# A change to a kernel

A Trainium2 kernel in raw Bass. Each change is traced through the code before it is run; then its result is given, and at the end why.

## The inputs

From the reference program:

~~~python
kernel_name = 'mk_adj_resnorm_d4_adj_r2_e2d566'
~~~

The reference program's inputs, by name, type and shape:

~~~text
x: float32 [4096, 128]
adj: float32 [4096, 4096]
L0_gnn_W_in: float32 [128, 128]
L0_gnn_W_out: float32 [128, 128]
L1_gnn_t: float32 [1]
L1_gnn_alpha: float32 [1]
L1_gnn_W: float32 [128, 128]
L1_gnn_b: float32 [128]
L2_gnn_W0: float32 [3, 128, 128]
L2_gnn_b0: float32 [128]
L2_gnn_W1: float32 [3, 128, 128]
L2_gnn_b1: float32 [128]
L3_gnn_beta1: float32 [1]
L3_gnn_beta2: float32 [1]
~~~

## The kernel

This version passes the check below. Parts that the changes do not touch are left out, as marked.

~~~python
import concourse.bass as bass
from concourse import mybir
from contextlib import ExitStack
def build_gnn_stack(nc, x, adj, w_in, w_out, alpha, w1t, b1, w2a, b2a, w2b, b2b, beta1, beta2, out):
    fp32 = mybir.dt.float32
    fp32r = mybir.dt.float32r
    ALU = mybir.AluOpType
    ACT = mybir.ActivationFunctionType
    AX = mybir.AxisListType
    P = 128
    N, D = x.shape
    NT = N // P
    Q = 32
    NA = P // Q
    RANGE = N // NA
    CH = 512
    NCH = N // CH
    TPC = CH // P
    GR = CH // Q
    NU = 8
    QC = RANGE // NU
    SETS = QC // Q
    TILE = SETS * CH
    ORDER = (0, 2, 1, 4, 3, 6, 5, 7)
    LR = 4
    SR = 4
    HR = 2
    WR = 2
    FR = 4
    OC = N // 2
    OT = 2
    NO = NT // OT
    EPS = 1e-5
    NEG = -1e9
    LEAK = 0.3
    NORM_MIN2 = 1e-24
    KINDS = ["in", "l1", "cheb1", "cheb2", "cheb1", "cheb2f"]
    RES_PASSES = [1, 5]
    AGG_DVE = [1, 3, 5]
    X_PASSES = [0, 1, 3, 5]
    LN_PASSES = [0, 1, 5]
    ELU_PASSES = [3, 5]
    FOLD_PASSES = [0, 1, 2, 3, 4]
    def nth(passes, p, k):
        return NCH * passes.index(p) + k
    ctx = ExitStack()
    with ctx:
        def sb(name, shape, dt=fp32):
            return ctx.enter_context(nc.sbuf_tensor(name, shape, dt))
        def sem(name):
            return ctx.enter_context(nc.semaphore(name))
        sc = sb("sc", [P, 3])
# ... lines 53 to 60 left out
        with nc.sbuf_tensor("ring", [P, FR, N], fp32) as ring:
# ... lines 62 to 65 left out
        with ExitStack() as passes_ctx:
            def sb_a(name, shape, dt=fp32):
                return passes_ctx.enter_context(nc.sbuf_tensor(name, shape, dt))
            xt = sb_a("xt", [P, N])
            t1t = sb_a("t1t", [P, N])
            with nc.sbuf_tensor("tring", [P, SR, SETS, CH], fp32) as tring:
                pass
            low_ring = sb_a("low_ring", [P, SR, SETS, CH], fp32r)
            with nc.sbuf_tensor("x_first", [P, 2, NT, D], fp32) as x_first:
# ... lines 75 to 119 left out
        x1_d = nc.dram_tensor("x1_d", [N, D], fp32, kind="Internal").ap()
        x2_d = nc.dram_tensor("x2_d", [N, D], fp32, kind="Internal").ap()
        x3_d = nc.dram_tensor("x3_d", [N, D], fp32, kind="Internal").ap()
        h_d = nc.dram_tensor("h_d", [N, D], fp32, kind="Internal").ap()
        hk_d = nc.dram_tensor("hk_d", [P, N], fp32, kind="Internal").ap()
        psum = ctx.enter_context(nc.psum_tensor("psum", [P, 8, CH], fp32))
        tflat = tring[:, :, :, :].rearrange("p a b c -> p (a b c)")
        out_s = tflat[:, 0:OC]
        col_s = tflat[:, OC:2 * OC]
        junk = tflat[:, 2 * OC:3 * OC]
        res = t1t[:, :].rearrange("p (t d) -> p t d", d=D)
        x0 = xt[:, :].rearrange("p (t d) -> p t d", d=D)
        xn = res
        x_folded = x_first[:, 1]
        def split_tile(u):
            return tring[:, u // 2 % SR]
        def low_tile(u):
            return low_ring[:, u // 2 % SR]
        def high_tile(u):
            return high_ring[:, u // 2 % HR]
        def whole_tile(u):
            return whole_ring[:, u // 2 % WR]
        loaded = [sem(f"loaded{i}") for i in range(FR)]
        consts = sem("consts")
        carried = sem("carried")
        x_in = sem("x_in")
        ident_ready = sem("ident_ready")
        o_pe = sem("o_pe")
        o_act = sem("o_act")
        o_dve = sem("o_dve")
        o_copied = sem("o_copied")
        o_mm = sem("o_mm")
        o_res = sem("o_res")
        dve_step = sem("dve_step")
        pool_step = sem("pool_step")
        transposed = sem("transposed")
# ... lines 156 to 221 left out
        def pairs(eng, body):
            body(0, 0)
            body(1, 1)
            with eng.Fori(1, NCH // 2) as m:
                body(m * 2, 0)
                body(m * 2 + 1, 1)
        def before(passes, p, k):
            whole = NCH * len([q for q in passes if q < p])
            return whole + k if p in passes else whole
        def wait_apart(eng, semaphore, value):
            eng.wait_ge(semaphore, value)
            eng.sem_inc(carried, 1)
        def wait_some(eng, semaphore, value):
            if not (isinstance(value, int) and value <= 0):
                eng.wait_ge(semaphore, value)
        def attention(eng, step):
            for tt in range(4):
                step(0, tt, True, tt >= 2, False)
            with eng.Fori(1, NT // 4 - 1) as g:
                for tt in range(4):
                    step(g, tt, True, True, True)
            for tt in range(4):
                step(NT // 4 - 1, tt, True, True, True)
            for tt in range(4):
                step(NT // 4, tt, False, tt < 2, True)
        def next_tile(g, tt):
            return (g, tt + 1) if tt < 3 else (g + 1, 0)
        def pt_cut(w, tt):
            return (slice(None), slice(4 * w, 4 * w + 4), slice(tt % 2 * P, (tt % 2 + 1) * P))
        def row(ap):
            return ap.rearrange("p a d -> p (a d)")
        class Steps:
            def __init__(self, eng, semaphore, base):
                self.eng, self.semaphore, self.base, self.n = eng, semaphore, base, 0
            def inc(self, instruction):
                instruction.then_inc(self.semaphore, 1)
                self.n += 1
            def wait(self):
                self.eng.wait_ge(self.semaphore, self.base + self.n)
        block = ctx.enter_context(nc.Block())
        @block.sync
        def _(sp):
            for sweep in range(2):
                for n in range(NO):
                    sp.wait_ge(o_pe, sweep * NO + n + 1)
                    sp.wait_ge(o_act, sweep * (OT * NO) + OT * (n + 1))
                    sp.wait_ge(o_dve, sweep * NO + n + 1)
                    src = adj[n * OT * P:(n + 1) * OT * P, sweep * OC:(sweep + 1) * OC]
                    sp.dma_start(ring[:, n % FR, :].rearrange("p (t c) -> p t c", t=OT),
                                 src.rearrange("(t p) c -> p t c", p=P)).then_inc(loaded[n % FR], 16)
            sp.wait_ge(o_pe, 2 * NO + FR)
            sp.wait_ge(o_act, OT * (2 * NO + FR))
            sp.wait_ge(o_dve, 2 * NO + FR)
            for p in range(6):
                with sp.Fori(0, NCH // 2) as m:
                    for kk in range(2):
                        for i in range(NU):
                            wait_apart(sp, transposed, m * (2 * NU) + (NU * (NCH * p + kk) + i + 1))
                            for a in range(NA):
                                c0 = RANGE * a + QC * ORDER[i]
                                src = adj[bass.ds(m * (2 * CH) + kk * CH, CH), c0:c0 + QC]
                                dst = load_ring[Q * a:Q * (a + 1), i % LR, :].rearrange("p (g c) -> p g c", c=QC)
                                sp.dma_start(dst, src.rearrange("(g q) c -> q g c", q=Q))\
                                  .then_inc(loaded[i % LR], 16)
                        if p in RES_PASSES:
                            sp.wait_ge(x_stored, 16 * NCH * (RES_PASSES.index(p) + 1))
                            wait_apart(sp, xr_used, m * 2 + (nth(RES_PASSES, p, kk) + 1))
                            x_d = x1_d if p == 1 else x2_d
                            sp.dma_start(xr[:, kk], x_d[bass.ds(m * (2 * CH) + kk * CH, CH), :]
                                         .rearrange("(t p) d -> p t d", p=P)).then_inc(xr_in[kk], 16)
            sp.wait_ge(mm_done, NU * NCH * 6 + NU)
            for layer in range(2):
                if layer == 1:
                    sp.wait_ge(pv_done, NT // 2)
                    sp.wait_ge(hk_stored, 16 * (NT // 2))
                    sp.dma_start(xt[:, :], hk_d).then_inc(h_loaded[0], 16)
                    sp.wait_ge(h_stored, 16 * (NT // 2))
                    sp.dma_start(xn[:, :, :], h_d.rearrange("(t p) d -> p t d", p=P)).then_inc(h_loaded[1], 16)
                with sp.Fori(0, NT // 4) as g:
                    for tt in range(4):
                        for q in range(4):
                            wait_apart(sp, tp_done, g * 32 + (8 * NT * layer + 8 * tt + 2 * q + 2))
                            cut = slice(q * 2 * CH, (q + 1) * 2 * CH)
                            sp.dma_start(ring[:, tt, cut], adj[bass.ds(g * 4 * P + tt * P, P), cut])\
                              .then_inc(a_loaded[tt][q], 16)
        N_CONSTS = 11
        LOADS_O = 2 * NO // FR * 16
        @block.tensor
        def _(pe):
# ... lines 311 to 313 left out
            pe.sem_inc(o_mm, 1)
            pe.sem_inc(ot_ready, 1)
            pe.sem_inc(tp_done, 8 * FR)
            pe.wait_ge(consts, 16 * N_CONSTS)
            pe.wait_ge(x_in, 16 * (1 + NA))
            pe.wait_ge(ident_ready, 4)
            with pe.Fori(0, 2) as sweep:
                pe.wait_ge(o_res, sweep + 1)
                for n in range(NO):
                    pe.wait_ge(loaded[n % FR], sweep * (LOADS_O // 2) + 16 * (n // FR + 1))
                    tile = ring[:, n % FR, :].rearrange("p (t c) -> p t c", t=OT)
                    for t in range(OT):
                        for c in range(OC // CH):
                            last = nc.tensor.matmul(psum[:, c, :], x0[:, n * OT + t, :],
                                                    tile[:, t, c * CH:(c + 1) * CH],
                                                    start=(n + t == 0), stop=(n == NO - 1 and t == OT - 1))
                    last.then_inc(o_pe, 1)
                pe.wait_ge(o_copied, sweep * 2 + 2)
                for t in range(NT // 2):
                    nc.tensor.matmul(psum[:, t // TPC, t % TPC * D:(t % TPC + 1) * D],
                                     out_s[:, t * P:(t + 1) * P], w_out_s[:, :], start=True, stop=True)
                for t in range(NT // 2):
                    last = nc.tensor.matmul(psum[:, 4, t:t + 1], col_s[:, t * P:(t + 1) * P], ones[:, :],
                                            start=True, stop=True)
                last.then_inc(o_mm, 1)
            pe.wait_ge(o_res, 3)
            pe.wait_ge(x_split, 4)
            pe.wait_ge(x_whole, 16 * 4 * NA)
            def multiply(p, k, parity, u):
                kk, t = divmod(u, TPC)
                if u % 2 == 0:
                    pe.wait_ge(low_made, k * (NU // 2) + (NU // 2 * NCH * p + u // 2 + 1))
                    high, low = high_tile(u), low_tile(u)
                else:
                    pe.wait_ge(transposed, k * NU + (NU * NCH * p + ORDER.index(u) + 1 + LR))
                    whole = whole_tile(u)
                for s in range(SETS):
                    start, stop = u + s == 0, (u == NU - 1 and s == SETS - 1)
                    if u % 2 == 0:
                        x_high_part, x_low_part = (xp[:, p % 2, kk, s, t // 2, i, :] for i in range(2))
                        nc.tensor.matmul(psum[:, parity, :], x_high_part, high[:, s, :], start=start, stop=stop)
                        nc.tensor.matmul(psum[:, parity, :], x_high_part, low[:, s, :], start=False, stop=stop)
                        last = nc.tensor.matmul(psum[:, parity, :], x_low_part, high[:, s, :],
                                                start=False, stop=stop)
                    else:
                        last = nc.tensor.matmul(psum[:, parity, :], xw[:, p % 2, kk, s, t // 2, :],
                                                whole[:, s, :], start=start, stop=stop)
                last.then_inc(mm_done, 1)
            def pass_steps(p):
                kind = KINDS[p]
                def rows(k):
                    pe.wait_ge(agg_act, NCH * p + k + 1)
                    if p in AGG_DVE:
                        pe.wait_ge(agg_dve, nth(AGG_DVE, p, 0) + k + 1)
                    pe.wait_ge(y_used, NCH * p + k + 1)
                    for t in range(TPC):
                        o = psum[:, 2, t * D:(t + 1) * D]
                        cut = slice(t * P, (t + 1) * P)
                        if kind == "in":
                            last = nc.tensor.matmul(o, agg_s[:, cut], w_in_s[:, :], start=True, stop=True)
                        elif kind == "l1":
                            last = nc.tensor.matmul(o, agg_s[:, cut], w1_s[:, :], start=True, stop=True)
                        elif kind == "cheb1":
                            last = nc.tensor.transpose(o, agg_s[:, cut], ident[:, :])
                        else:
                            w = w2_s[:, (p - 3) // 2]
                            nc.tensor.matmul(o, st0[:, cut], w[:, 0, :], start=True, stop=False)
                            nc.tensor.matmul(o, st1[:, cut], w[:, 1, :], start=False, stop=False)
                            last = nc.tensor.matmul(o, agg_s[:, cut], w[:, 2, :], start=False, stop=True)
                    last.then_inc(y_ready, 1)
                def columns(k):
                    if p not in X_PASSES:
                        return
                    if p == 5:
                        pe.wait_ge(ns_ready, k + 1)
                    else:
                        pe.wait_ge(ys_ready, NCH * p + k + 1)
                    pe.wait_ge(xt_done, before(X_PASSES, p, k) + 1)
                    for t in range(TPC):
                        src = ns[:, t, :] if p == 5 else ys[:, t, :]
                        last = nc.tensor.transpose(psum[:, 3, t * P:(t + 1) * P], src, ident[:, :])
                    last.then_inc(x_ready, 1)
                return rows, columns
# ... lines 397 to 400 left out
                def chunk(k, parity):
                    first = isinstance(k, int) and k == 0
                    for u in range(NU):
                        if first and p > 0 and u % TPC == 0:
                            pe.wait_ge(folded[u // TPC], NA * 16 * (NCH // 2) * p)
                            pe.wait_ge(folded_whole[u // TPC], NA * 16 * (NCH // 2) * p)
                        multiply(p, k, parity, u)
                        if u == 1 and not first:
                            rows(k - 1)
                        if u == 1 and first and p > 0:
                            last_rows(NCH - 1)
                        if u == TPC - 1 and first and p > 0:
                            last_columns(NCH - 1)
                    if not first:
                        columns(k - 1)
# ... lines 416 to 418 left out
            for layer in range(2):
# ... lines 420 to 422 left out
                BLOCKS = ({0: 3, 2: 4, 4: 5, 6: 6, 7: 7}, {2: 0, 4: 1, 6: 2})
                def product(block):
                    for u in range(4 * block, 4 * block + 4):
                        for v, probs in ((v_h, pt_h), (v_h, pt_l), (v_l, pt_h)):
                            last = nc.tensor.matmul(psum[:, 6, 0:PT2], v[:, u, :], probs[:, u, :],
                                                    start=(u == 0 and v is v_h and probs is pt_h),
                                                    stop=(u == NT - 1 and v is v_l))
                    if block == 7:
                        last.then_inc(pv_done, 1)
                def step(g, tt, scores, back, ends):
                    if scores:
                        pe.wait_ge(ql_ready, g * 4 + (R0 + tt + 1))
                    for q in range(4):
# ... lines 436 to 449 left out
                        for w in (2 * q, 2 * q + 1):
# ... lines 451 to 464 left out
                            if ends and tt % 2 and w == 1:
                                G = g * 2 + (tt // 2 - 2)
# ... lines 467 to 482 left out
        SWEEP_STEPS = NO * OT + 4
        POST_STEPS = {"in": 2, "l1": 3, "cheb1": 0, "cheb2": 1, "cheb2f": 6}
        H_STEPS = (3, 6)
        @block.vector
        def _(ve):
# ... lines 488 to 491 left out
            ve.sem_inc(y_used, 1)
            ve.sem_inc(s_masked, 2)
            ve.sem_inc(ev_low, 2)
            ve.wait_ge(x_in, 16 * (1 + NA))
            ve.wait_ge(consts, 16 * N_CONSTS)
            deg_c = psum[:, 4, 0:NT // 2]
            with ve.Fori(0, 2) as sweep:
                steps = Steps(ve, dve_step, sweep * SWEEP_STEPS)
                acc = psum[:, 4:8, :].rearrange("p b c -> p (b c)")
                for n in range(NO):
                    ve.wait_ge(loaded[n % FR], sweep * (LOADS_O // 2) + 16 * (n // FR + 1))
                    tile = ring[:, n % FR, :].rearrange("p (t c) -> p t c", t=OT)
                    for t in range(OT):
                        if n + t == 0:
                            ins = nc.vector.tensor_copy(acc, tile[:, t, :])
                        else:
                            steps.wait()
                            ins = nc.vector.tensor_tensor(acc, acc, tile[:, t, :], ALU.add)
                        steps.inc(ins)
                    steps.wait()
                    ve.sem_inc(o_dve, 1)
                ve.wait_ge(o_mm, sweep + 2)
                half = slice(0, NT // 2)
                steps.inc(nc.vector.tensor_scalar(tmp_a[:, half], deg_c, 0.0, None, ALU.is_gt))
                steps.wait()
                steps.inc(nc.vector.tensor_tensor(tmp_b[:, half], deg_c, tmp_a[:, half], ALU.mult))
                steps.wait()
                steps.inc(nc.vector.scalar_tensor_tensor(tmp_b[:, half], tmp_b[:, half], 1.0, tmp_a[:, half],
                                                         ALU.add, ALU.subtract))
                steps.wait()
                steps.inc(nc.vector.reciprocal(inv_c[:, :], tmp_b[:, half]))
                steps.wait()
                for t in range(NT // 2):
                    node_tile = bass.ds(sweep * (NT // 2) + t, 1)
                    last = nc.vector.scalar_tensor_tensor(
                        row(res[:, node_tile, :]), psum[:, t // TPC, t % TPC * D:(t % TPC + 1) * D],
                        inv_c[:, t:t + 1], row(x0[:, node_tile, :]), ALU.mult, ALU.add)
                last.then_inc(o_res, 1)
            steps = Steps(ve, dve_step, 2 * SWEEP_STEPS)
            ve.wait_ge(o_act, OT * (2 * NO + FR))
            ve.wait_ge(o_res, 3)
            deg = rowp[:, 0, :]
            steps.inc(nc.vector.tensor_tensor(deg, rowp[:, 0, :], rowp[:, 1, :], ALU.add))
            steps.inc(nc.vector.tensor_scalar(om_a[:, :], sc[:, 0:1], -1.0, 1.0, ALU.mult, ALU.add))
            steps.wait()
            steps.inc(nc.vector.tensor_scalar(tmp_a[:, :], deg, 0.0, None, ALU.is_gt))
            steps.wait()
            steps.inc(nc.vector.tensor_tensor(tmp_b[:, :], deg, tmp_a[:, :], ALU.mult))
            steps.wait()
            steps.inc(nc.vector.scalar_tensor_tensor(tmp_b[:, :], tmp_b[:, :], 1.0, tmp_a[:, :],
                                                     ALU.add, ALU.subtract))
            steps.wait()
            steps.inc(nc.vector.reciprocal(inv_r[:, :], tmp_b[:, :]))
            steps.wait()
            steps.inc(nc.vector.tensor_scalar(tmp_b[:, :], deg, sc[:, 0:1], om_a[:, :], ALU.mult, ALU.add))
            steps.wait()
            steps.inc(nc.vector.tensor_scalar(tmp_a[:, :], tmp_b[:, :], 0.0, None, ALU.is_equal))
            steps.wait()
            steps.inc(nc.vector.tensor_tensor(tmp_b[:, :], tmp_b[:, :], tmp_a[:, :], ALU.add))
            steps.wait()
            steps.inc(nc.vector.reciprocal(inv_1[:, :], tmp_b[:, :]))
            steps.inc(nc.vector.tensor_scalar(tmp_a[:, :], tmp_a[:, :], -1.0, 1.0, ALU.mult, ALU.add))
            steps.wait()
            steps.inc(nc.vector.tensor_tensor(inv_1[:, :], inv_1[:, :], tmp_a[:, :], ALU.mult))
            steps.wait()
            def moments(steps, src, tiles):
                for t in range(tiles):
                    last = nc.vector.bn_stats(stats[:, t, :], src[:, t, :])
                steps.inc(last)
                wait_apart(ve, steps.semaphore, steps.base + steps.n)
                for t in range(tiles):
                    last = nc.vector.bn_aggr(mv[:, t, :], stats[:, t, :])
                steps.inc(last)
                steps.wait()
                nc.vector.tensor_scalar(var_s[:, 0:tiles], mv[:, 0:tiles, 1], EPS, None, ALU.add).then_inc(var_ready, 1)
            def transpose(p, k, i):
                u = ORDER[i]
                ve.wait_ge(loaded[i % LR], k * (32 * NA) + (LOADS_O + 16 * NA * (2 * NCH * p + i // LR + 1)))
                back = NU if u % 2 == 0 else 2 * WR
                ve.wait_ge(mm_done, k * NU + (NU * NCH * p + u + 1 - back + NU))
                dst = split_tile(u) if u % 2 == 0 else whole_tile(u)
                src = load_ring[:, i % LR, :].rearrange("p (g b q) -> p g b q", g=GR, q=Q)
                nc.vector.transpose(dst.rearrange("p b (g q) -> p g b q", q=Q), src).then_inc(transposed, 1)
            def pass_steps(p, post_base):
# ... lines 576 to 591 left out
                def ys_free(k, parity):
                    wait_some(ve, x_stored, before(LN_PASSES, p, k) * 16)
                    if p == 5:
                        wait_some(ve, xn_copied, k)
                    if p in FOLD_PASSES:
                        n = NA * 16 * (NCH // 2 * FOLD_PASSES.index(p) + parity)
                        for done in (folded, folded_whole):
                            wait_some(ve, done[1 - parity], (k - parity) * (NA * 8) + n)
                    else:
                        for done in (folded, folded_whole):
                            ve.wait_ge(done[1], NA * 16 * (NCH // 2 * len(FOLD_PASSES)))
                    wait_some(ve, x_ready, before(X_PASSES, p, k))
                def layernorm(k, p_index, src):
                    ve.wait_ge(rstd_ready, k + (p_index + 1))
                    for t in range(TPC):
                        last = nc.vector.tensor_scalar(ys[:, t, :], src[:, t, :], mv[:, t, 0:1],
                                                       rstd[:, t:t + 1], ALU.subtract, ALU.mult)
                    last.then_inc(ys_ready, 1)
                    split(k)
                def split(k):
                    if p in FOLD_PASSES:
                        ve.wait_ge(ys_ready, k + (NCH * p + 1))
                        nc.vector.tensor_copy(yp[:, :, 0, :], ys[:, 0:4:2, :]).then_inc(ys_high, 1)
                        ve.wait_ge(ys_high, k + (nth(FOLD_PASSES, p, 0) + 1))
                        nc.vector.tensor_tensor(yp[:, :, 1, :], ys[:, 0:4:2, :], yp[:, :, 0, :].bitcast(fp32),
                                                ALU.subtract).then_inc(ys_split, 1)
                def residual(k, parity):
                    ve.wait_ge(xr_in[parity], k * 8 + (16 - 8 * parity + 8 * NCH * RES_PASSES.index(p)))
                def epilogue(k, parity, stage):
# ... lines 621 to 688 left out
                    elif stage == 2 and kind == "cheb2f":
# ... lines 690 to 698 left out
                        steps.wait()
                        nc.vector.tensor_scalar(ss[:, :], ss[:, :], NORM_MIN2, None, ALU.max).then_inc(ss_ready, 1)
                    elif stage == 3:
                        if kind == "cheb2f":
# ... lines 703 to 712 left out
            for p in range(6):
                last_aggregate, last_epilogue = aggregate, epilogue
                aggregate, epilogue = pass_steps(p, post_base)
                def chunk(k, parity):
                    for i in range(4):
                        transpose(p, k, i)
                    if isinstance(k, int) and k == 0:
                        if p > 0:
                            last_aggregate(NCH - 1, 1)
                            for stage in range(4):
                                last_epilogue(NCH - 1, 1, stage)
                        for i in range(4, NU):
                            transpose(p, k, i)
                        return
                    aggregate(k - 1, 1 - parity)
                    for i in range(4, NU - 1):
                        transpose(p, k, i)
                    epilogue(k - 1, 1 - parity, 0)
                    epilogue(k - 1, 1 - parity, 1)
                    transpose(p, k, NU - 1)
                    epilogue(k - 1, 1 - parity, 2)
                    epilogue(k - 1, 1 - parity, 3)
# ... lines 735 to 743 left out
            for layer in range(2):
                R0 = NT * layer
                G0 = NT // 2 * layer
                def mask(g, tt, q):
                    ve.wait_ge(a_loaded[tt][q], g * 16 + 16 * (NT // 4 * layer + 1))
                    part = ring[:, tt, q * 2 * CH:(q + 1) * 2 * CH]
                    nc.vector.tensor_scalar(part, part, 0.0, NEG, ALU.is_le, ALU.mult).then_inc(masked, 1)
                def query_low(g, tt):
                    ve.wait_ge(qh_ready, g * 4 + (R0 + tt + 1))
                    nc.vector.tensor_tensor(q_l[:, tt % 2, :], q_f[:, 1, :], q_h[:, tt % 2, :].bitcast(fp32),
                                            ALU.subtract).then_inc(ql_ready, 1)
                def values_low(part):
                    ve.wait_ge(v_high, 2 * layer + part + 1)
                    half = slice(part * (NT // 2), (part + 1) * (NT // 2))
                    nc.vector.tensor_tensor(v_l[:, half, :], xn[:, half, :], v_h[:, half, :].bitcast(fp32),
                                            ALU.subtract).then_inc(v_split, 1)
                def finish_rows(g, tt):
                    G = g * 2 + (tt // 2 - 2)
# ... lines 762 to 795 left out
                def finish_norm(g, tt):
                    G = g * 2 + (tt // 2 - 2)
# ... lines 798 to 854 left out
        def _(act):
            act.sem_inc(o_act, OT * FR)
            act.sem_inc(xt_done, 1)
            act.sem_inc(hk_ready, 1)
            act.dma_start(x0, x.rearrange("(t p) d -> p t d", p=P)).then_inc(x_in, 16)
            for a in range(NA):
                act.dma_start(x_folded[Q * a:Q * (a + 1)], x[RANGE * a:RANGE * (a + 1), :]
                              .rearrange("(b q) d -> q b d", q=Q)).then_inc(x_in, 16)
            act.dma_start(w_out_s[:, :], w_out).then_inc(consts, 16)
            act.dma_start(w_in_s[:, :], w_in).then_inc(consts, 16)
            act.dma_start(w1_s[:, :], w1t).then_inc(consts, 16)
            act.dma_start(w2_s[:, 0], w2a.rearrange("j d e -> d j e")).then_inc(consts, 16)
            act.dma_start(w2_s[:, 1], w2b.rearrange("j d e -> d j e")).then_inc(consts, 16)
            act.dma_start(b1_s[:, :], b1.partition_broadcast(P)).then_inc(consts, 16)
            act.dma_start(b2_s[:, 0], b2a.partition_broadcast(P)).then_inc(consts, 16)
            act.dma_start(b2_s[:, 1], b2b.partition_broadcast(P)).then_inc(consts, 16)
            act.dma_start(sc[:, 0:1], alpha.partition_broadcast(P)).then_inc(consts, 16)
            act.dma_start(sc[:, 1:2], beta1.partition_broadcast(P)).then_inc(consts, 16)
            act.dma_start(sc[:, 2:3], beta2.partition_broadcast(P)).then_inc(consts, 16)
            act.wait_ge(x_in, 16 * (1 + NA))
            for kk in range(2):
                for t in (0, 2):
                    b0 = (kk * TPC + t) * NA
                    nc.scalar.activation(xp[:, 0, kk, :, t // 2, 0, :], x_folded[:, b0:b0 + NA, :], ACT.Copy)\
                      .then_inc(x_high, 1)
            with act.Fori(0, 2) as sweep:
                for n in range(NO):
                    act.wait_ge(loaded[n % FR], sweep * (LOADS_O // 2) + 16 * (n // FR + 1))
                    tile = ring[:, n % FR, :].rearrange("p (t c) -> p t c", t=OT)
                    for t in range(OT):
                        act.wait_ge(o_act, sweep * (OT * NO) + (OT * (FR + n) + t))
                        nc.scalar.activation(junk, tile[:, t, :], ACT.Copy,
                                             accum_out=rowp[:, bass.ds(sweep, 1), n * OT + t:n * OT + t + 1]
                                             .rearrange("p a b -> p (a b)")).then_inc(o_act, 1)
                act.wait_ge(o_mm, sweep + 1)
                act.wait_ge(o_pe, sweep * NO + (NO + FR))
                nc.scalar.activation(out_s, psum[:, 0:4, :].rearrange("p b c -> p (b c)"), ACT.Copy)\
                  .then_inc(o_copied, 1)
                act.wait_ge(o_dve, sweep * NO + (NO + FR))
                nc.scalar.activation(col_s, psum[:, 4:8, :].rearrange("p b c -> p (b c)"), ACT.Copy)\
                  .then_inc(o_copied, 1)
            act.wait_ge(consts, 16 * N_CONSTS)
            def high_part(p, k, u):
                act.wait_ge(transposed, k * NU + (NU * NCH * p + ORDER.index(u) + 1 + LR))
                act.wait_ge(mm_done, k * NU + (NU * NCH * p + u + 1 - 2 * HR + NU))
                nc.scalar.activation(high_tile(u), split_tile(u), ACT.Copy).then_inc(high_made, 1)
            def pass_steps(p):
                kind = KINDS[p]
                def stage(k, parity):
                    cut = bass.ds(k * CH, CH)
                    act.wait_ge(y_ready, k + (NCH * p + 1))
                    if kind in ("cheb2", "cheb2f"):
                        act.wait_ge(xt_done, before(X_PASSES, p, 0) + 1)
                        nc.scalar.activation(st0[:, :], xt[:, cut], ACT.Copy)
                        act.wait_ge(agg_act, NCH * p)
                        nc.scalar.activation(st1[:, :], t1t[:, cut], ACT.Copy).then_inc(agg_act, 1)
                        return
                    act.wait_ge(mm_done, k * NU + (NU * (NCH * p + 2)))
                    if kind == "l1":
                        nc.scalar.activation(agg_s[:, :], psum[:, parity, :], ACT.Identity, scale=sc[:, 0:1])\
                          .then_inc(agg_act, 1)
                    elif kind == "in":
                        nc.scalar.activation(agg_s[:, :], psum[:, parity, :], ACT.Copy).then_inc(agg_act, 1)
                    else:
                        wait_some(act, agg_act, NCH * p)
                        nc.scalar.activation(t1t[:, cut], psum[:, parity, :], ACT.Copy)
                        nc.scalar.activation(agg_s[:, :], psum[:, parity, :], ACT.Copy).then_inc(agg_act, 1)
                def elu(k):
                    if p in ELU_PASSES:
                        act.wait_ge(elu_in, k + (before(ELU_PASSES, p, 0) + 1))
                        nc.scalar.activation(ns[:, :, :], ns[:, :, :], ACT.Exp).then_inc(elu_out, 1)
                def columns(k):
                    if p in X_PASSES:
                        wait_apart(act, x_ready, k + (before(X_PASSES, p, 0) + 1))
                        nc.scalar.activation(xt[:, bass.ds(k * CH, CH)], psum[:, 3, :], ACT.Copy).then_inc(xt_done, 1)
                def rows_out(k):
                    act.wait_ge(ys_ready, NCH * p + k + 1)
                    if p in LN_PASSES:
                        x_d = (x1_d, x2_d, x3_d)[LN_PASSES.index(p)]
                        rows = x_d[k * CH:(k + 1) * CH, :].rearrange("(t p) d -> p t d", p=P)
                        act.dma_start(rows, ys[:, :, :]).then_inc(x_stored, 16)
                    if p in FOLD_PASSES:
                        m, kk = divmod(k, 2)
                        for s in range(NA):
                            act.dma_start(xw[Q * m:Q * (m + 1), (p + 1) % 2, kk, s], ys[Q * s:Q * (s + 1), 1:4:2, :])\
                              .then_inc(folded_whole[kk], 16)
                return stage, elu, columns, rows_out
# ... lines 942 to 965 left out
            for layer in range(2):
# ... lines 967 to 973 left out
                def query_high(g, tt):
                    act.wait_ge(q_made, g * 4 + (R0 + tt + 1))
                    nc.scalar.activation(q_h[:, tt % 2, :], q_f[:, 1, :], ACT.Copy).then_inc(qh_ready, 1)
                def step(g, tt, scores, back, ends):
                    more = scores and not (isinstance(g, int) and g * 4 + tt == NT - 1)
                    exp = (scores or tt == 0) and not (isinstance(g, int) and g * 4 + tt == 0)
                    G = g * 2 + (tt // 2 - 2)
# ... lines 981 to 1010 left out
                for part in range(2):
                    half = slice(part * (NT // 2), (part + 1) * (NT // 2))
                    nc.scalar.activation(v_h[:, half, :], xn[:, half, :], ACT.Copy).then_inc(v_high, 1)
                attention(act, step)
        @block.gpsimd
        def _(pool):
            nc.gpsimd.memset(ones[:, :], 1.0).then_inc(ident_ready, 1)
            nc.gpsimd.memset(mhalf[:, :], -0.5).then_inc(ident_ready, 1)
            nc.gpsimd.memset(ident[:, :], 0.0).then_inc(ident_ready, 1)
            pool.wait_ge(ident_ready, 3)
            nc.gpsimd.affine_select(out=ident[:, :], in_=ident[:, :], compare_op=ALU.not_equal, fill=1.0,
                                    base=0, pattern=[[-1, P]], channel_multiplier=1).then_inc(ident_ready, 1)
            pool.sem_inc(hy_free, 1)
            pool.sem_inc(hk_free, 1)
            for kk in range(2):
                for t in (1, 3):
                    b0 = (kk * TPC + t) * NA
                    for a in range(NA):
                        rows = x[RANGE * a + Q * b0:RANGE * a + Q * (b0 + NA), :]
                        pool.dma_start(xw[Q * a:Q * (a + 1), 0, kk, :, t // 2, :],
                                       rows.rearrange("(s q) d -> q s d", q=Q)).then_inc(x_whole, 16)
            pool.wait_ge(x_in, 16 * (1 + NA))
            for kk in range(2):
                for t in (0, 2):
                    b0 = (kk * TPC + t) * NA
# ... lines 1036 to 1039 left out
            def low_part(p, k, u):
                pool.wait_ge(high_made, NU // 2 * (NCH * p + k) + u // 2 + 1)
                nc.gpsimd.tensor_tensor(low_tile(u), split_tile(u), high_tile(u).bitcast(fp32), ALU.subtract)\
                  .then_inc(low_made, 1)
            def variance(p, k):
                if p in LN_PASSES:
                    pool.wait_ge(var_ready, nth(LN_PASSES, p, k) + 1)
                    nc.gpsimd.tensor_tensor(rstd[:, :], var_s[:, :], mhalf[:, :], ALU.pow).then_inc(rstd_ready, 1)
            def fold(p, k):
                m, kk = divmod(k, 2)
                if p in FOLD_PASSES:
                    pool.wait_ge(ys_split, nth(FOLD_PASSES, p, k) + 1)
                    for s in range(NA):
                        pool.dma_start(xp[Q * m:Q * (m + 1), (p + 1) % 2, kk, s], yp[Q * s:Q * (s + 1)])\
                          .then_inc(folded[kk], 16)
                if p == 5:
                    pool.wait_ge(ys_ready, NCH * p + k + 1)
                    nc.gpsimd.tensor_copy(xn[:, k * TPC:(k + 1) * TPC, :], ys[:, :, :]).then_inc(xn_copied, 1)
                    pool.wait_ge(ss_ready, k + 1)
                    nc.gpsimd.tensor_tensor(rn[:, :], ss[:, :], mhalf[:, :], ALU.pow).then_inc(rn_ready, 1)
# ... lines 1060 to 1076 left out
            for layer in range(2):
                R0 = NT * layer
                def query(g, tt):
                    if not (layer == 0 and isinstance(g, int) and g * 4 + tt == 0):
                        pool.wait_ge(ql_ready, g * 4 + (R0 + tt))
                    cut = bass.ds(g * (4 * P) + tt * P, P)
                    nc.gpsimd.tensor_tensor(q_f[:, 0, :], k_h[:, cut].bitcast(fp32), k_l[:, cut].bitcast(fp32),
                                            ALU.add).then_inc(q_raw, 1)
                    wait_apart(pool, q_raw, g * 4 + (R0 + tt + 1))
                    nc.gpsimd.tensor_scalar(q_f[:, 1, :], q_f[:, 0, :], sc[:, 1 + layer:2 + layer], None, ALU.mult)\
                      .then_inc(q_made, 1)
                def x3_rows(G):
                    return bass.ds(G * PT2, PT2)
                def step(g, tt, scores, back, ends):
                    G = g * 2 + (tt // 2 - 2)
# ... lines 1092 to 1126 left out
_INS = ["x", "adj", "L0_gnn_W_in", "L0_gnn_W_out", "L1_gnn_alpha", "L1_gnn_W", "L1_gnn_b",
        "L2_gnn_W0", "L2_gnn_b0", "L2_gnn_W1", "L2_gnn_b1", "L3_gnn_beta1", "L3_gnn_beta2"]
def kernel(**inputs):
# ... lines 1130 to 1135 left out
    for name in _INS:
# ... lines 1137 to 1141 left out
        args.append(nc.dram_tensor(f"in_{name}_dram", a.shape, mybir.dt.from_np(a.dtype),
                                   kind="ExternalInput").ap())
    out = nc.dram_tensor("out_dram", (4096, 128), mybir.dt.float32, kind="ExternalOutput").ap()
# ... lines 1145 to 1148 left out
~~~

## The check

Each version is built for the chip and then run in the instruction-level simulator with its race detector on. The run must end, and the outputs must be finite and agree with the reference within bounds. A version can fail by a data race, a semaphore race, a deadlock, NaN or inf, wrong values, a read of memory that it has not written, or a refusal by the build. The simulator fills memory that was never written with NaN and refuses most reads of bytes that still belong to an earlier tile. The race detector takes semaphore waits and drains, with what follows from them, as order. Queue order serves between TensorE's matmuls and transposes, except in the row-tile case below; on another engine it does not order a compute instruction's write after an earlier compute instruction's read, whatever the distance. It also counts as data races, when nothing orders them, two engines on one PSUM bank and 32-partition quadrant, reads included; two matmuls from different row tiles of one tiling mode into one bank and quadrant; and two Pool instructions in which different Q7 cores both read or both write the same 16 partitions, the cores being counted from each operand's start partition. A wait on an engine's compute instruction covers its earlier compute instructions. Most reads of SBUF or PSUM bytes last written under another tensor's name are refused, padding included.

## Change 1, to the kernel above

~~~diff
--- before.py
+++ after.py
@@ -124,9 +124,9 @@
         hk_d = nc.dram_tensor("hk_d", [P, N], fp32, kind="Internal").ap()
         psum = ctx.enter_context(nc.psum_tensor("psum", [P, 8, CH], fp32))
         tflat = tring[:, :, :, :].rearrange("p a b c -> p (a b c)")
-        out_s = tflat[:, 0:OC]
-        col_s = tflat[:, OC:2 * OC]
-        junk = tflat[:, 2 * OC:3 * OC]
+        out_s = tflat[:, 2 * OC:3 * OC]
+        col_s = tflat[:, 3 * OC:4 * OC]
+        junk = xw[:, 1].rearrange("p k s j d -> p (k s j d)")
         res = t1t[:, :].rearrange("p (t d) -> p t d", d=D)
         x0 = xt[:, :].rearrange("p (t d) -> p t d", d=D)
         xn = res
@@ -140,8 +140,10 @@
         def whole_tile(u):
             return whole_ring[:, u // 2 % WR]
         loaded = [sem(f"loaded{i}") for i in range(FR)]
+        tile_in = [sem(f"tile_in{i}") for i in range(LR)]
         consts = sem("consts")
         carried = sem("carried")
+        x0_in = [sem("x0_in0"), sem("x0_in1")]
         x_in = sem("x_in")
         ident_ready = sem("ident_ready")
         o_pe = sem("o_pe")
@@ -149,6 +151,7 @@
         o_dve = sem("o_dve")
         o_copied = sem("o_copied")
         o_mm = sem("o_mm")
+        o_scale = sem("o_scale")
         o_res = sem("o_res")
         dve_step = sem("dve_step")
         pool_step = sem("pool_step")
@@ -261,17 +264,23 @@
         block = ctx.enter_context(nc.Block())
         @block.sync
         def _(sp):
+            first = FR * OT
+            rows = x.rearrange("(t p) d -> p t d", p=P)
+            sp.dma_start(x0[:, 0:first, :], rows[:, 0:first, :]).then_inc(x0_in[0], 16)
             for sweep in range(2):
                 for n in range(NO):
+                    if sweep == 0 and n == 1:
+                        sp.dma_start(x0[:, first:NT, :], rows[:, first:NT, :]).then_inc(x0_in[1], 16)
                     sp.wait_ge(o_pe, sweep * NO + n + 1)
                     sp.wait_ge(o_act, sweep * (OT * NO) + OT * (n + 1))
                     sp.wait_ge(o_dve, sweep * NO + n + 1)
                     src = adj[n * OT * P:(n + 1) * OT * P, sweep * OC:(sweep + 1) * OC]
                     sp.dma_start(ring[:, n % FR, :].rearrange("p (t c) -> p t c", t=OT),
                                  src.rearrange("(t p) c -> p t c", p=P)).then_inc(loaded[n % FR], 16)
-            sp.wait_ge(o_pe, 2 * NO + FR)
-            sp.wait_ge(o_act, OT * (2 * NO + FR))
-            sp.wait_ge(o_dve, 2 * NO + FR)
+            done = 2 * NO + FR - FR // 2
+            sp.wait_ge(o_pe, done)
+            sp.wait_ge(o_act, OT * done)
+            sp.wait_ge(o_dve, done)
             for p in range(6):
                 with sp.Fori(0, NCH // 2) as m:
                     for kk in range(2):
@@ -282,7 +291,7 @@
                                 src = adj[bass.ds(m * (2 * CH) + kk * CH, CH), c0:c0 + QC]
                                 dst = load_ring[Q * a:Q * (a + 1), i % LR, :].rearrange("p (g c) -> p g c", c=QC)
                                 sp.dma_start(dst, src.rearrange("(g q) c -> q g c", q=Q))\
-                                  .then_inc(loaded[i % LR], 16)
+                                  .then_inc(tile_in[i % LR], 16)
                         if p in RES_PASSES:
                             sp.wait_ge(x_stored, 16 * NCH * (RES_PASSES.index(p) + 1))
                             wait_apart(sp, xr_used, m * 2 + (nth(RES_PASSES, p, kk) + 1))
@@ -314,12 +323,11 @@
             pe.sem_inc(o_mm, 1)
             pe.sem_inc(ot_ready, 1)
             pe.sem_inc(tp_done, 8 * FR)
-            pe.wait_ge(consts, 16 * N_CONSTS)
-            pe.wait_ge(x_in, 16 * (1 + NA))
-            pe.wait_ge(ident_ready, 4)
+            pe.wait_ge(x0_in[0], 16)
             with pe.Fori(0, 2) as sweep:
-                pe.wait_ge(o_res, sweep + 1)
                 for n in range(NO):
+                    if n == FR:
+                        pe.wait_ge(x0_in[1], 16)
                     pe.wait_ge(loaded[n % FR], sweep * (LOADS_O // 2) + 16 * (n // FR + 1))
                     tile = ring[:, n % FR, :].rearrange("p (t c) -> p t c", t=OT)
                     for t in range(OT):
@@ -328,15 +336,21 @@
                                                     tile[:, t, c * CH:(c + 1) * CH],
                                                     start=(n + t == 0), stop=(n == NO - 1 and t == OT - 1))
                     last.then_inc(o_pe, 1)
-                pe.wait_ge(o_copied, sweep * 2 + 2)
-                for t in range(NT // 2):
-                    nc.tensor.matmul(psum[:, t // TPC, t % TPC * D:(t % TPC + 1) * D],
-                                     out_s[:, t * P:(t + 1) * P], w_out_s[:, :], start=True, stop=True)
+                pe.wait_ge(ident_ready, 4)
+                pe.wait_ge(consts, 16 * N_CONSTS)
+                pe.wait_ge(o_copied, sweep * 5 + 1)
                 for t in range(NT // 2):
                     last = nc.tensor.matmul(psum[:, 4, t:t + 1], col_s[:, t * P:(t + 1) * P], ones[:, :],
                                             start=True, stop=True)
                 last.then_inc(o_mm, 1)
-            pe.wait_ge(o_res, 3)
+                pe.wait_ge(o_scale, sweep + 1)
+                for bank in range(4):
+                    pe.wait_ge(o_copied, sweep * 5 + bank + 2)
+                    for t in range(TPC):
+                        cut = slice((bank * TPC + t) * P, (bank * TPC + t + 1) * P)
+                        last = nc.tensor.matmul(psum[:, 4 + bank, t * D:(t + 1) * D], out_s[:, cut], w_out_s[:, :],
+                                                start=True, stop=True)
+                    last.then_inc(o_mm, 1)
             pe.wait_ge(x_split, 4)
             pe.wait_ge(x_whole, 16 * 4 * NA)
             def multiply(p, k, parity, u):
@@ -492,11 +506,10 @@
             ve.sem_inc(y_used, 1)
             ve.sem_inc(s_masked, 2)
             ve.sem_inc(ev_low, 2)
-            ve.wait_ge(x_in, 16 * (1 + NA))
-            ve.wait_ge(consts, 16 * N_CONSTS)
             deg_c = psum[:, 4, 0:NT // 2]
             with ve.Fori(0, 2) as sweep:
                 steps = Steps(ve, dve_step, sweep * SWEEP_STEPS)
+                ve.wait_ge(o_res, sweep + 1)
                 acc = psum[:, 4:8, :].rearrange("p b c -> p (b c)")
                 for n in range(NO):
                     ve.wait_ge(loaded[n % FR], sweep * (LOADS_O // 2) + 16 * (n // FR + 1))
@@ -510,7 +523,7 @@
                         steps.inc(ins)
                     steps.wait()
                     ve.sem_inc(o_dve, 1)
-                ve.wait_ge(o_mm, sweep + 2)
+                ve.wait_ge(o_mm, sweep * 5 + 2)
                 half = slice(0, NT // 2)
                 steps.inc(nc.vector.tensor_scalar(tmp_a[:, half], deg_c, 0.0, None, ALU.is_gt))
                 steps.wait()
@@ -521,39 +534,44 @@
                 steps.wait()
                 steps.inc(nc.vector.reciprocal(inv_c[:, :], tmp_b[:, half]))
                 steps.wait()
+                ve.sem_inc(o_scale, 1)
+                ve.wait_ge(x0_in[1], 16)
                 for t in range(NT // 2):
+                    if t % TPC == 0:
+                        ve.wait_ge(o_mm, sweep * 5 + (t // TPC + 3))
                     node_tile = bass.ds(sweep * (NT // 2) + t, 1)
                     last = nc.vector.scalar_tensor_tensor(
-                        row(res[:, node_tile, :]), psum[:, t // TPC, t % TPC * D:(t % TPC + 1) * D],
+                        row(res[:, node_tile, :]), psum[:, 4 + t // TPC, t % TPC * D:(t % TPC + 1) * D],
                         inv_c[:, t:t + 1], row(x0[:, node_tile, :]), ALU.mult, ALU.add)
                 last.then_inc(o_res, 1)
-            steps = Steps(ve, dve_step, 2 * SWEEP_STEPS)
-            ve.wait_ge(o_act, OT * (2 * NO + FR))
-            ve.wait_ge(o_res, 3)
-            deg = rowp[:, 0, :]
-            steps.inc(nc.vector.tensor_tensor(deg, rowp[:, 0, :], rowp[:, 1, :], ALU.add))
-            steps.inc(nc.vector.tensor_scalar(om_a[:, :], sc[:, 0:1], -1.0, 1.0, ALU.mult, ALU.add))
-            steps.wait()
-            steps.inc(nc.vector.tensor_scalar(tmp_a[:, :], deg, 0.0, None, ALU.is_gt))
-            steps.wait()
-            steps.inc(nc.vector.tensor_tensor(tmp_b[:, :], deg, tmp_a[:, :], ALU.mult))
-            steps.wait()
-            steps.inc(nc.vector.scalar_tensor_tensor(tmp_b[:, :], tmp_b[:, :], 1.0, tmp_a[:, :],
-                                                     ALU.add, ALU.subtract))
-            steps.wait()
-            steps.inc(nc.vector.reciprocal(inv_r[:, :], tmp_b[:, :]))
-            steps.wait()
-            steps.inc(nc.vector.tensor_scalar(tmp_b[:, :], deg, sc[:, 0:1], om_a[:, :], ALU.mult, ALU.add))
-            steps.wait()
-            steps.inc(nc.vector.tensor_scalar(tmp_a[:, :], tmp_b[:, :], 0.0, None, ALU.is_equal))
-            steps.wait()
-            steps.inc(nc.vector.tensor_tensor(tmp_b[:, :], tmp_b[:, :], tmp_a[:, :], ALU.add))
-            steps.wait()
-            steps.inc(nc.vector.reciprocal(inv_1[:, :], tmp_b[:, :]))
-            steps.inc(nc.vector.tensor_scalar(tmp_a[:, :], tmp_a[:, :], -1.0, 1.0, ALU.mult, ALU.add))
-            steps.wait()
-            steps.inc(nc.vector.tensor_tensor(inv_1[:, :], inv_1[:, :], tmp_a[:, :], ALU.mult))
-            steps.wait()
+            def row_scales():
+                steps = Steps(ve, dve_step, 2 * SWEEP_STEPS)
+                ve.wait_ge(o_act, OT * (2 * NO + FR))
+                ve.wait_ge(consts, 16 * N_CONSTS)
+                deg = rowp[:, 0, :]
+                steps.inc(nc.vector.tensor_tensor(deg, rowp[:, 0, :], rowp[:, 1, :], ALU.add))
+                steps.inc(nc.vector.tensor_scalar(om_a[:, :], sc[:, 0:1], -1.0, 1.0, ALU.mult, ALU.add))
+                steps.wait()
+                steps.inc(nc.vector.tensor_scalar(tmp_a[:, :], deg, 0.0, None, ALU.is_gt))
+                steps.wait()
+                steps.inc(nc.vector.tensor_tensor(tmp_b[:, :], deg, tmp_a[:, :], ALU.mult))
+                steps.wait()
+                steps.inc(nc.vector.scalar_tensor_tensor(tmp_b[:, :], tmp_b[:, :], 1.0, tmp_a[:, :],
+                                                         ALU.add, ALU.subtract))
+                steps.wait()
+                steps.inc(nc.vector.reciprocal(inv_r[:, :], tmp_b[:, :]))
+                steps.wait()
+                steps.inc(nc.vector.tensor_scalar(tmp_b[:, :], deg, sc[:, 0:1], om_a[:, :], ALU.mult, ALU.add))
+                steps.wait()
+                steps.inc(nc.vector.tensor_scalar(tmp_a[:, :], tmp_b[:, :], 0.0, None, ALU.is_equal))
+                steps.wait()
+                steps.inc(nc.vector.tensor_tensor(tmp_b[:, :], tmp_b[:, :], tmp_a[:, :], ALU.add))
+                steps.wait()
+                steps.inc(nc.vector.reciprocal(inv_1[:, :], tmp_b[:, :]))
+                steps.inc(nc.vector.tensor_scalar(tmp_a[:, :], tmp_a[:, :], -1.0, 1.0, ALU.mult, ALU.add))
+                steps.wait()
+                steps.inc(nc.vector.tensor_tensor(inv_1[:, :], inv_1[:, :], tmp_a[:, :], ALU.mult))
+                steps.wait()
             def moments(steps, src, tiles):
                 for t in range(tiles):
                     last = nc.vector.bn_stats(stats[:, t, :], src[:, t, :])
@@ -566,7 +584,7 @@
                 nc.vector.tensor_scalar(var_s[:, 0:tiles], mv[:, 0:tiles, 1], EPS, None, ALU.add).then_inc(var_ready, 1)
             def transpose(p, k, i):
                 u = ORDER[i]
-                ve.wait_ge(loaded[i % LR], k * (32 * NA) + (LOADS_O + 16 * NA * (2 * NCH * p + i // LR + 1)))
+                ve.wait_ge(tile_in[i % LR], k * (32 * NA) + 16 * NA * (2 * NCH * p + i // LR + 1))
                 back = NU if u % 2 == 0 else 2 * WR
                 ve.wait_ge(mm_done, k * NU + (NU * NCH * p + u + 1 - back + NU))
                 dst = split_tile(u) if u % 2 == 0 else whole_tile(u)
@@ -715,12 +733,17 @@
                 aggregate, epilogue = pass_steps(p, post_base)
                 def chunk(k, parity):
                     for i in range(4):
+                        if p == 0 and isinstance(k, int) and k == 0 and i == 2:
+                            ve.wait_ge(o_pe, 2 * NO + FR)
+                            ve.wait_ge(o_act, OT * (2 * NO + FR))
                         transpose(p, k, i)
                     if isinstance(k, int) and k == 0:
                         if p > 0:
                             last_aggregate(NCH - 1, 1)
                             for stage in range(4):
                                 last_epilogue(NCH - 1, 1, stage)
+                        else:
+                            row_scales()
                         for i in range(4, NU):
                             transpose(p, k, i)
                         return
@@ -856,7 +879,7 @@
             act.sem_inc(o_act, OT * FR)
             act.sem_inc(xt_done, 1)
             act.sem_inc(hk_ready, 1)
-            act.dma_start(x0, x.rearrange("(t p) d -> p t d", p=P)).then_inc(x_in, 16)
+            act.wait_ge(loaded[1], 16)
             for a in range(NA):
                 act.dma_start(x_folded[Q * a:Q * (a + 1)], x[RANGE * a:RANGE * (a + 1), :]
                               .rearrange("(b q) d -> q b d", q=Q)).then_inc(x_in, 16)
@@ -871,7 +894,7 @@
             act.dma_start(sc[:, 0:1], alpha.partition_broadcast(P)).then_inc(consts, 16)
             act.dma_start(sc[:, 1:2], beta1.partition_broadcast(P)).then_inc(consts, 16)
             act.dma_start(sc[:, 2:3], beta2.partition_broadcast(P)).then_inc(consts, 16)
-            act.wait_ge(x_in, 16 * (1 + NA))
+            act.wait_ge(x_in, 16 * NA)
             for kk in range(2):
                 for t in (0, 2):
                     b0 = (kk * TPC + t) * NA
@@ -886,13 +909,14 @@
                         nc.scalar.activation(junk, tile[:, t, :], ACT.Copy,
                                              accum_out=rowp[:, bass.ds(sweep, 1), n * OT + t:n * OT + t + 1]
                                              .rearrange("p a b -> p (a b)")).then_inc(o_act, 1)
-                act.wait_ge(o_mm, sweep + 1)
-                act.wait_ge(o_pe, sweep * NO + (NO + FR))
-                nc.scalar.activation(out_s, psum[:, 0:4, :].rearrange("p b c -> p (b c)"), ACT.Copy)\
-                  .then_inc(o_copied, 1)
+                act.wait_ge(o_mm, sweep * 5 + 1)
                 act.wait_ge(o_dve, sweep * NO + (NO + FR))
                 nc.scalar.activation(col_s, psum[:, 4:8, :].rearrange("p b c -> p (b c)"), ACT.Copy)\
                   .then_inc(o_copied, 1)
+                act.wait_ge(o_pe, sweep * NO + (NO + FR))
+                for bank in range(4):
+                    nc.scalar.activation(out_s[:, bank * CH:(bank + 1) * CH], psum[:, bank, :], ACT.Copy)\
+                      .then_inc(o_copied, 1)
             act.wait_ge(consts, 16 * N_CONSTS)
             def high_part(p, k, u):
                 act.wait_ge(transposed, k * NU + (NU * NCH * p + ORDER.index(u) + 1 + LR))
@@ -1022,6 +1046,7 @@
                                     base=0, pattern=[[-1, P]], channel_multiplier=1).then_inc(ident_ready, 1)
             pool.sem_inc(hy_free, 1)
             pool.sem_inc(hk_free, 1)
+            pool.wait_ge(loaded[2], 16)
             for kk in range(2):
                 for t in (1, 3):
                     b0 = (kk * TPC + t) * NA
@@ -1029,7 +1054,7 @@
                         rows = x[RANGE * a + Q * b0:RANGE * a + Q * (b0 + NA), :]
                         pool.dma_start(xw[Q * a:Q * (a + 1), 0, kk, :, t // 2, :],
                                        rows.rearrange("(s q) d -> q s d", q=Q)).then_inc(x_whole, 16)
-            pool.wait_ge(x_in, 16 * (1 + NA))
+            pool.wait_ge(x_in, 16 * NA)
             for kk in range(2):
                 for t in (0, 2):
                     b0 = (kk * TPC + t) * NA
~~~

### Trace

1. Hunks in order.
- `out_s` and `col_s` move to `tring` slots 2 and 3; `junk` becomes `xw[:, 1]`.
- New semaphores: `tile_in[4]`, `x0_in[2]`, `o_scale`.
- SP loads `x0` in two parts; the wait before the passes drops from 36 to 34 chunks; tile loads signal `tile_in`.
- TensorE loses the `x_in` and `o_res` waits, computes degrees first, and puts output products in banks 4–7, one `o_mm` per bank.
- VectorE waits on `o_res` itself, sends `o_scale`, reads banks 4–7, and runs `row_scales` inside chunk 0.
- ScalarE starts after `loaded[1]`, copies the column sums first, then four single banks.
- Pool waits on `loaded[2]`; `x_in` counts to 64.

2. Sizes. N=4096, NT=32, NO=16, FR=4, OC=2048. `tring` has 4·4·512 = 8192 elements, so 2·OC:3·OC is slot 2 and 3·OC:4·OC is slot 3, both in bounds. `xw[:, 1]` is indexed kk(2), s(4), j(2), d(128), which gives 2048 elements, the width of `tile[:, t, :]`. The allocation of `xw` is left out, so its neighbours cannot be placed. As for SBUF growth, nothing is allocated.

3. Does `junk` collide inside `xw`? Pool's initial DMAs write `xw[..., 0, ...]`, the other half. Successive junk writes are apart by `act.wait_ge(o_act, ...)`. Pass 0 writes half 1 by DMA only after `act.wait_ge(ys_ready, ...)`, and VectorE makes `ys` after `row_scales`, which waits `o_act` at 72 (initial 8 plus 64). The overwrite is ordered. Pass 1 reads DMA data under the name `xw`.

4. `x0` arrival. First part: tiles 0..7. n=0..3 use `n * OT + t` = 0..7, after `x0_in[0]`. n=4 starts at tile 8, after `if n == FR: pe.wait_ge(x0_in[1], 16)`. VectorE reads tiles 0..31 after `x0_in[1]`; part 0 reaches it through TensorE's wait and `o_mm`. Covered on both consumers.

5. Can the new starting waits hang? SP's n=0..3 need `o_pe` ≤ 4 and `o_act` ≤ 8; ScalarE's initial increment of 8 precedes its wait on `loaded[1]`. The initial increments of `o_pe` and `o_dve` are left out, but the old final count `2 * NO + FR` fixes them at 4. So `loaded[1]` and `loaded[2]` fill unaided. Could Pool's wait be met by a mixture? The next load of slot 2, n=6, needs `o_pe` 7, hence TensorE has consumed n=2 after all its 16 increments arrived. The first DMA alone meets the value 16. No hang and no mixture.

6. Count `o_mm`. Initial 1. Sweep 0: degrees give 2, banks give 3,4,5,6; sweep 1: 7 and 8..11. VectorE waits 2 or 7 for degrees and `sweep * 5 + t // TPC + 3`, that is 3..6 or 8..11. ScalarE waits 1 or 6 before rewriting `col_s` and `out_s`, so all sweep 0 products are done. `o_copied`: column copy gives 1 or 6, banks 2..5 or 7..10; TensorE waits `sweep*5+1` and `sweep*5+bank+2`. All agree.

7. PSUM in one sweep. Banks 0–3 hold the products, 4–7 VectorE's `acc`. ScalarE reads 4–7 after `o_dve` 20; TensorE writes degrees in bank 4 after that copy. ScalarE meanwhile reads 0–3. VectorE reads `deg_c`, then `steps.wait()` and `ve.sem_inc(o_scale, 1)`; only then does TensorE overwrite bank 4. While VectorE reads bank 4+b, TensorE may write only later banks. The Trainium skill's PSUM page says a `first_mm` clears only its own bank's bits; each output here is one matmul with `start=True`, so nothing open is lost.

8. Was removing TensorE's `o_res` wait safe? Sweep 1 writes banks 0–3. VectorE no longer reads them, and ScalarE's four copies are done by `o_copied` 5, waited before bank 7's products. Banks 4–7 are reused by VectorE after `ve.wait_ge(o_res, sweep + 1)`, value 2, raised by the last residual instruction. That wait also orders `inv_c`'s rewrite. At sweep 0 it needs 1; the initial increment is left out, but the old waits of 1 and 3 imply it. Pass 0 writes banks 0, 1, then 2 and 3, all copied out.

9. The early tile loads. `done` = 34 means 30 chunks finished, so sweep 1's n=12 and 13, in `ring` slots 0 and 1 (32 KiB), are free. `load_ring` is 4·16·128·4 bytes = 32 KiB. Its declaration (lines 62 to 65) is left out; starting at the base of `ring` would make it cover exactly those slots. This remains an assumption. `tile_in[i % LR]` gets 4·16 = 64 per load and 128 per chunk; the wait `k*128 + 64*(16p + i//4 + 1)` matches, and a slot reloads only after `transposed`.

10. First transposes. i=0 and 1 are u=0 and 2: `tring` slots 0 and 1, no longer `out_s` and `col_s`. i=2 is u=1 into `whole_ring`, after the added `o_pe` 36 and `o_act` 72. i=3 is u=4, slot 2, `out_s`; i=5 is u=6, slot 3, `col_s`. VectorE has already waited `o_mm` 11, so TensorE's reads of both are over. ScalarE's first `high_part` follows `transposed`, which follows that same chain: its ring reads precede `o_copied`, TensorE waited on that, VectorE on TensorE. Closed.

11. `row_scales`. It increments `dve_step` twelve times, as before, starting at base 72, and no step lies between. Its waits also cover the earlier writes of `res`, since a wait on a VectorE instruction covers earlier ones. `inv_r` and `inv_1` are ready before chunk 1's `aggregate`. `consts` is waited there before `sc`. One reservation: the line setting `post_base` is left out; if it used the outer `steps`, that name now denotes the sweep's object. It cannot be settled.

12. Other removed waits. TensorE now waits `ident_ready` and `consts` before `ones` and `w_out_s`. `x_in` receives four DMAs, 64, and both printed waiters ask for 64. ScalarE issues all constants before its sweep, so TensorE's wait for 176 is met.

13. Weighing: no printed access is unordered and every count closes. The riskiest new access is the early load into `load_ring`, closed by `sp.wait_ge(o_pe, done)` and its two companions if the hidden layout is as inferred; next come `post_base` and where `xw` lies. The forecast is a pass, with those hidden lines as the remaining risk.

Verdict before the run: it passes the check (chance of passing: 79 in 100).

### Result

The version passed the check.

## Why change 1 passed

A near version failed with a semaphore race:

~~~text
SemaphoreRace: SP (I-250) increments semaphore 102:loaded2 from 128 to 144 and is not ordered after Activation (I-13208)'s wait for it >= 128, which can be met by SP (I-177) (incremented it to 128) and also by this update: on hardware the wait may pass after either.
~~~

From that version to this one:

~~~diff
--- before.py
+++ after.py
@@ -141,4 +141,5 @@
             return whole_ring[:, u // 2 % WR]
         loaded = [sem(f"loaded{i}") for i in range(FR)]
+        tile_in = [sem(f"tile_in{i}") for i in range(LR)]
         consts = sem("consts")
         carried = sem("carried")
@@ -291,5 +292,5 @@
                                 dst = load_ring[Q * a:Q * (a + 1), i % LR, :].rearrange("p (g c) -> p g c", c=QC)
                                 sp.dma_start(dst, src.rearrange("(g q) c -> q g c", q=Q))\
-                                  .then_inc(loaded[i % LR], 16)
+                                  .then_inc(tile_in[i % LR], 16)
                         if p in RES_PASSES:
                             sp.wait_ge(x_stored, 16 * NCH * (RES_PASSES.index(p) + 1))
@@ -584,5 +585,5 @@
             def transpose(p, k, i):
                 u = ORDER[i]
-                ve.wait_ge(loaded[i % LR], k * (32 * NA) + (LOADS_O + 16 * NA * (2 * NCH * p + i // LR + 1)))
+                ve.wait_ge(tile_in[i % LR], k * (32 * NA) + 16 * NA * (2 * NCH * p + i // LR + 1))
                 back = NU if u % 2 == 0 else 2 * WR
                 ve.wait_ge(mm_done, k * NU + (NU * NCH * p + u + 1 - back + NU))
~~~

The change lowers SP's gate from `2 * NO + FR` = 36 to `done` = 34. Less four initial credits, that is 30 of 32 chunks, so chunks n=14 and n=15 of sweep 1 may still be in flight when tile loads start. The fragile place is the semaphore behind those loads.

In the near version tile load i=2 ended in `.then_inc(loaded[i % LR], 16)`. SP's wait on `transposed` for 3 is within the four initial credits implied by `+ LR`, so nothing else holds it. ScalarE's wait for n=14 of sweep 1 is 64 + 16·4 = 128 on `loaded[2]`. The message names exactly that: SP raises `loaded2` from 128 to 144, unordered with Activation's wait for 128. Increments of both DMAs could make up 128 before n=14 has landed; the Trainium skill's DMA page gives this hazard and asks for one semaphore per in-flight slot. That page and the message agree.

`tile_in` keeps it right: `.then_inc(tile_in[i % LR], 16)` leaves `loaded` to the chunks, and VectorE's wait drops `LOADS_O` = 128. In the earlier kernel, SP's waits for 36 on `o_pe` and `o_dve` and for 72 on `o_act` put every `loaded` wait of the two sweeps before the first tile load. The chip was not run.

The trace in hindsight. The forecast was right. Step 9 decided it, by matching `tile_in` counts of 64 per load and 128 per chunk against VectorE's wait. It did not ask what sharing `loaded` would have done once the gate fell to 34; step 5 asked about a mixture only for Pool's new wait.

Step 1 is false in "drops from 36 to 34 chunks": 36 and 34 are semaphore values with four initial credits, so the chunks are 32 and 30, as step 9 counts.

Steps 5, 8, 9 and 11 rested on left-out initial increments, the place of `load_ring`, and `post_base`; step 2 left the place of `xw` open. The pass settles these doubts for the simulator only.

To carry over. When a gate between two phases is loosened so that DMAs of both can be in flight, check whether they raise the same semaphore, and whether an old wait's value can be met by a new DMA's increments.
